# A change to a kernel

A Trainium2 kernel in raw Bass. Each change is traced through the code before it is run; then its result is given, and at the end why.

## The inputs

From the reference program:

~~~python
kernel_name = 'mk_seq_postln_d2_jaxref_r8_b3e881'
~~~

The reference program's inputs, by name, type and shape:

~~~text
L0_attn_x: float32 [16, 256, 128]
L0_attn_time_maa_x: float32 [1, 1, 128]
L0_attn_time_maa_w: float32 [1, 1, 128]
L0_attn_time_maa_k: float32 [1, 1, 128]
L0_attn_time_maa_v: float32 [1, 1, 128]
L0_attn_time_maa_r: float32 [1, 1, 128]
L0_attn_time_maa_g: float32 [1, 1, 128]
L0_attn_time_maa_w1: float32 [128, 160]
L0_attn_time_maa_w2: float32 [5, 32, 128]
L0_attn_time_decay: float32 [1, 1, 128]
L0_attn_time_decay_w1: float32 [128, 64]
L0_attn_time_decay_w2: float32 [64, 128]
L0_attn_W_r: float32 [128, 128]
L0_attn_W_k: float32 [128, 128]
L0_attn_W_v: float32 [128, 128]
L0_attn_W_g: float32 [128, 128]
L0_attn_W_o: float32 [128, 128]
L0_attn_ln_w: float32 [128]
L0_attn_ln_b: float32 [128]
L0_ffn_gate_w: float32 [8, 128]
L0_ffn_w1: float32 [8, 128, 512]
L0_ffn_b1: float32 [8, 512]
L0_ffn_w2: float32 [8, 512, 128]
L0_ffn_b2: float32 [8, 128]
L1_attn_Wq: float32 [128, 128]
L1_attn_Wk: float32 [128, 128]
L1_attn_Wv: float32 [128, 128]
L1_attn_cwq: float32 [128, 4]
L1_attn_cwk: float32 [128, 4]
L1_attn_cwv: float32 [128, 4]
L1_attn_Wb: float32 [128, 4]
L1_attn_Wid: float32 [128, 128]
L1_attn_alpha_id: float32 [4]
L1_attn_firs: float32 [4, 32, 3]
L1_attn_firl: float32 [4, 32, 63]
L1_attn_gW1: float32 [144, 128]
L1_attn_gb1: float32 [128]
L1_attn_gW2: float32 [128, 4]
L1_attn_gb2: float32 [4]
L1_attn_log_temp: float32 [4, 4]
L1_attn_floor_param: float32 [4, 4]
L1_attn_conv_res_logit: float32 [4]
L1_attn_o_norm_w: float32 [32]
L1_attn_Wo: float32 [128, 128]
L1_ffn_gate_w: float32 [128, 8]
L1_ffn_gate_b: float32 [8]
L1_ffn_w1: float32 [8, 128, 512]
L1_ffn_b1: float32 [8, 512]
L1_ffn_w2: float32 [8, 512, 128]
L1_ffn_b2: float32 [8, 128]
~~~

## The kernel

This version passes the check below. Parts that the changes do not touch are left out, as marked.

~~~python
from contextlib import ExitStack
import numpy as np
import concourse.bass as bass
from concourse import mybir
F32 = mybir.dt.float32
U32 = mybir.dt.uint32
I32 = mybir.dt.int32
ALU = mybir.AluOpType
ACT = mybir.ActivationFunctionType
AX_X = mybir.AxisListType.X
P = 128
SEQ = 256
NSEQ = 16
TOK = NSEQ * SEQ
GT = 4
GTOK = GT * P
GSEQ = GTOK // SEQ
NG = TOK // GTOK
# ... lines 19 to 25 left out
NT_TOP1 = TOK // P + NE
most_tiles = lambda rows: (rows + NE * (P - 1)) // P
RT = TOK // P
LT = (RT + NE - 1 + 7) // 8 * 8
class Steps:
    def __init__(self, sem):
        self.sem, self.n = sem, 0
    def restart(self, eng):
        eng.sem_clear(self.sem)
        self.n = 0
    def mark(self, ins):
        ins.then_inc(self.sem, 1)
        self.n += 1
        return self.n
def shape_constants():
    p = np.arange(P)
    c = {}
    j, i = (p % 32)[:, None], np.arange(32)[None, :]
    c["diag"] = np.concatenate([i < j, i >= j], 1)
    c["heads4"] = ((p % 32) // 8)[:, None] == np.arange(4)[None, :]
    c["same8"] = (p // 8)[:, None] == (p // 8)[None, :]
    c["mean8"] = c["same8"] / 8.0
    c["center8"] = np.eye(P) - c["mean8"]
    c["repeat"] = np.concatenate([p[:, None] == 32 * q + (p % 32)[None, :] for q in range(4)], 1)
    c["token"] = p[:, None] + P * np.arange(8)[None, :]
    c["token"][:, GT:] += TOK - GTOK
    c["chunk_token"] = SEQ * (GT * np.arange(GT)[None, :] + p[:, None] // 32) + p[:, None] % 32
    c["region"] = np.broadcast_to(np.arange(8.0) * REGION, (P, 8))
    c["row"] = p[:, None]
    c["tiles"] = np.broadcast_to(np.arange(80.0), (P, 80))
    c["experts"] = np.broadcast_to(np.arange(8.0), (P, 8))
    c["before"] = p[:, None] < p[None, :]
    c["ones"] = np.ones((P, P))
    c["limits"] = np.broadcast_to(np.arange(TOK // P) * float(P), (P, TOK // P))
    c["sel16"] = p[:, None] == (32 * (np.arange(16) // 4) + np.arange(16) % 4)[None, :]
    c["stat"] = np.where(p % 4 == 3, 1.0, 1.0 / 32)[:, None]
    c["ident"] = np.eye(P)
    c["strict"] = -1.0 * (i > j)
    c["incl"] = 1.0 * (i >= j)
    c["eye32"] = i == j
    c["same32"] = (p // 32)[:, None] == (p // 32)[None, :]
    return {k: v.astype(np.float32) for k, v in c.items()}
def constant_columns(first, last):
    at, where = 0, {}
    for k, v in shape_constants().items():
        where[k] = (at, at + v.shape[1])
        at += v.shape[1]
    start, end = where[first][0], where[last][1]
    return {k: (a - start, b - start) for k, (a, b) in where.items() if start <= a and b <= end}, slice(start, end)
def tile_table(v, then, run, C, cnt, over, base, skipped, le, lt, ef, ends, NT, route, s_ends):
    v.tensor_copy(ends[:], run[0:1, :]).then_inc(s_ends, 1)
    then(v.tensor_tensor(cnt[:], run[0:1, :], C["region"][0:1, :], ALU.subtract))
    then(v.tensor_tensor(over[:], cnt[:].unsqueeze(2).broadcast_to([1, NE, TOK // P]),
                         C["limits"][0:1, :].unsqueeze(1).broadcast_to([1, NE, TOK // P]), ALU.is_gt))
    then(v.tensor_reduce(cnt[:], over[:], AX_X, ALU.add))
    v.tensor_copy(base[0][:, 4:], cnt[:])
    then(v.tensor_scalar(skipped[:], cnt[:], -1.0, float(REGION // P), ALU.mult, ALU.add))
    for q in range(3):
        a, b, d = base[q % 2], base[1 - q % 2], 1 << q
        then(v.tensor_tensor(b[:, 4:], a[:, 4:], a[:, 4 - d:4 + NE - d], ALU.add))
    j_of = C["tiles"][0:1, 0:NT]
    then(v.tensor_tensor(le[:], base[1][:, 4:].unsqueeze(1).broadcast_to([1, NT, NE]),
                         j_of.unsqueeze(2).broadcast_to([1, NT, NE]), ALU.is_le))
    v.tensor_reduce(ef[:, 0], le[:], AX_X, ALU.add)
    then(v.tensor_tensor(lt[:], le[:], skipped[:].unsqueeze(1).broadcast_to([1, NT, NE]), ALU.mult))
    then(v.tensor_reduce(ef[:, 1], lt[:], AX_X, ALU.add))
    then(v.tensor_tensor(ef[:, 1], ef[:, 1], j_of, ALU.add))
    then(v.tensor_scalar(ef[:, 0], ef[:, 0], float(NE - 1), None, ALU.min))
    then(v.tensor_scalar(ef[:, 1], ef[:, 1], float(DUMMY), None, ALU.min))
    v.tensor_copy(route["expert"][:], ef[:, 0])
    return v.tensor_copy(route["tile"][:], ef[:, 1])
def end_pads(eng, s_ends, ends, pad, regions, experts, s_pads):
    eng.wait_ge(s_ends, 1)
    for e in experts:
        end = eng.value_load(ends[0:1, e:e + 1], min_val=0, max_val=e * REGION + TOK)
        eng.dma_start(regions[bass.ds(end, P), :], pad[:]).then_inc(s_pads, 16)
def lion_stage(nc, sem, x_in, x_out, w, consts, route):
    where, columns = constant_columns("diag", "ident")
    D_MIX, D_DECAY, NF = 32, 64, 5
    PE8 = P + NE
# ... lines 106 to 114 stand in the diff
            return ctx.enter_context(nc.sbuf_tensor("a_" + name, shape, dt))
        def bank(name, shape=(P, GTOK)):
            return ctx.enter_context(nc.psum_tensor("a_" + name, list(shape), F32))
        con = sb("con", [P, columns.stop - columns.start])
        C = {k: con[:, a:b] for k, (a, b) in where.items()}
        maa = sb("maa", [P, 6])
        maa_w1 = sb("maa_w1", [P, 6 * D_MIX])
        maa_w2 = sb("maa_w2", [P, 2, P])
        dec_w1 = sb("dec_w1", [P, D_DECAY])
        dec_w2 = sb("dec_w2", [D_DECAY, P])
        decay = sb("decay", [P, 1])
        wT = sb("wT", [P, 5, P])
        lnwb = sb("lnwb", [P, 2])
        eps = sb("eps", [P, 2])
        xr = [sb(f"xr{i}", [P, GT, P]) for i in range(2)]
        xp = [sb(f"xp{i}", [P, GSEQ, SEQ + 2]) for i in range(2)]
        dx = sb("dx", [P, GTOK])
        nb = sb("nb", [P, GTOK])
        uf = sb("uf", [P, GTOK])
        ysb = sb("ysb", [P, GTOK])
        Ec = sb("Ec", [P, GSEQ, SEQ + 1])
        power = sb("power", [P, 1])
        vr = sb("vr", [P, GT])
        xin = sb("xin", [P, GTOK])
        hid1 = sb("hid1", [P, GTOK])
        xf = [sb(f"xf{i}", [P, GTOK]) for i in range(NF)]
        hdec = sb("hdec", [P, GTOK])
        ew = sb("ew", [P, GTOK])
        ones = sb("ones", [P, SEQ])
        E = sb("E", [P, 2, GTOK])
        ex = sb("ex", [P, 2, 2, GTOK])
        rk = [sb(f"rk{i}", [P, 4, GTOK]) for i in range(2)]
        kx = sb("kx", [P, 2, GTOK // 32, 4, 32])
        vx = [sb(f"vx{i}", [P, GTOK // 32, P]) for i in range(2)]
        vt = sb("vt", [P, GT, P])
        kt = sb("kt", [P, GT, P])
        st = [sb(f"st{i}", [P, GT, P]) for i in range(2)]
        at = [sb(f"at{i}", [P, 4, 2, P]) for i in range(2)]
        earlier = sb("earlier", [P, 32], U32)
        sq = sb("sq", [P, GTOK])
        sd = sb("sd", [P, GTOK])
        rs = sb("rs", [P, GTOK])
        gs = [sb(f"gs{i}", [P, GTOK]) for i in range(2)]
        th = sb("th", [P, GTOK])
        wv = sb("wv", [P, P])
        ya = sb("ya", [P, GTOK])
        yn = sb("yn", [P, GTOK])
        z = sb("z", [P, GT, P])
        bst = sb("bst", [P, GT, 6])
        mv = sb("mv", [P, GT, 2])
        rsv = sb("rsv", [P, GT])
        xo = [[sb(f"xo{i}{k}", [P, GT, ROW]) for k in range(2)] for i in range(2)]
        gw = sb("gw", [P, NE])
        won = sb("won", [P, P])
        woe = sb("woe", [P, P + NE])
        gsum = sb("gsum", [P, NE])
        xg = [sb(f"xg{i}", [P, GT, NE]) for i in range(2)]
        rl = sb("rl", [P, GT, NE])
        lg = sb("lg", [P, GT, NE])
        top = sb("top", [P, GT, 8])
        tex = sb("tex", [P, GT, 8])
        idx = sb("idx", [P, GT, 8], U32)
        idf = sb("idf", [P, 2, GT])
        pick = sb("pick", [P, 2, GT, NE])
        c0 = sb("c0", [P, 2 + GT, NE])
        c1 = sb("c1", [P, 2 + GT, NE])
        c2 = sb("c2", [P, 1 + GT, NE])
        run = sb("run", [P, NE])
        tok = sb("tok", [P, 2 * GT])
        pl = sb("pl", [P, GT, NE])
        mine = sb("mine", [P, 2, GT, NE])
        pf = sb("pf", [P, 2, GT])
        seat = [sb(f"seat{i}", [P, 2, GT], U32) for i in range(2)]
        se = sb("se", [P, GT])
        pad = sb("pad", [P, ROW])
        cnt = sb("cnt", [1, NE])
        over = sb("over", [1, NE, TOK // P])
        base = [sb(f"base{i}", [1, 4 + NE]) for i in range(2)]
        skipped = sb("skipped", [1, NE])
        le = sb("le", [1, NT_TOP2, NE])
        lt = sb("lt", [1, NT_TOP2, NE])
        ef = sb("ef", [1, 2, NT_TOP2])
        ends = sb("ends", [1, NE], I32)
        S4 = bank("scores", (P, 4, GTOK))
        Y = bank("y_bank")[:, :]
        X0, X1, X2 = [bank(f"free{i}")[:, :] for i in range(3)]
        s_w, s_zero, s_fz = sem("lion_weights_in"), sem("lion_constants_set"), sem("lion_factor_zeros_set")
        s_x = [sem(f"lion_rows_in_{i}") for i in range(2)]
        s_xr = [sem(f"lion_residual_in_{i}") for i in range(2)]
        s_xin = sem("lion_mix_input")
        s_h, s_ht, s_mm = sem("lion_mix_hidden"), sem("lion_mix_tanh"), sem("lion_mix_factors")
        s_xf, s_hd, s_hdt = sem("lion_factor_inputs"), sem("lion_decay_hidden"), sem("lion_decay_tanh")
        s_wd, s_ew = sem("lion_decay_logits"), sem("lion_decay_exp")
# ... lines 208 to 214 stand in the diff
        s_stp, s_st = sem("lion_states"), sem("lion_states_masked")
        s_sc, s_ata, s_atd = sem("lion_scores"), sem("lion_scores_copied"), sem("lion_diagonals_masked")
        s_y, s_sq = sem("lion_y"), sem("lion_y_squared")
        s_wvp, s_wv, s_ln = sem("lion_wv_product"), sem("lion_wv_copied"), sem("lion_norm_weights_halved")
        s_th = sem("lion_gate_tanh")
        s_var, s_sd, s_yn = sem("lion_y_variance"), sem("lion_y_deviation"), sem("lion_y_gated")
        s_o, s_z, s_lsd, s_xo = sem("lion_projected"), sem("lion_sum_stats"), sem("lion_sum_deviation"), sem("lion_rows_ready")
        s_out, s_lnv = [sem(f"lion_rows_out_{i}") for i in range(2)], sem("lion_y_logarithm")
        s_wg, s_wgc, s_xgp = sem("lion_gate_products"), sem("lion_gate_products_copied"), sem("lion_first_gate_sums")
        s_rl, s_top, s_tex, s_pick = sem("lion_gate_logits"), sem("lion_top_shifted"), sem("lion_top_exps"), sem("lion_picks")
        s_cnt, s_slot, s_scat, s_xb = sem("lion_counts"), sem("lion_slots"), [sem(f"lion_rows_scattered_{i}") for i in range(2)], sem("lion_second_rows")
        s_padr, s_ends, s_pads, s_mw = sem("lion_pad_row"), sem("lion_region_ends"), sem("lion_pads_out"), sem("lion_expert_weights_in")
        s_dve, s_pool = sem("lion_vector_steps"), sem("lion_pool_steps")
        by_group = lambda a: a.rearrange("p (j g) -> p g j", g=4)
        block = ctx.enter_context(nc.Block())
        @block.sync
        def _(sp):
            one = lambda rows, n: rows[n]
            load_x = lambda n: sp.dma_start(xp[n % 2][:, :, 1:SEQ + 1], xT_rows[n]).then_inc(s_x[n % 2], 16)
            sp.wait_ge(s_zero, 4)
            load_x(0)
            loads = [(con[:], consts[:, columns]), (maa[:], w["maa"]), (maa_w1[:, 0:NF * D_MIX], w["maa_w1"]),
                     (dec_w1[:], w["dec_w1"]), (dec_w2[:], w["dec_w2"]), (decay[:], w["decay"]),
                     (wT[:], w["wT"]), (woe[:, 0:P], w["wT"][:, 4, :]), (lnwb[:], w["lnwb"]), (gw[:], route["gate_w"])]
            for dst, src in loads:
                sp.dma_start(dst, src).then_inc(s_w, 16)
            for f in range(NF):
                r = D_MIX * f if f < 4 else D_DECAY
                sp.dma_start(maa_w2[r:r + D_MIX, f // 4, :], w["maa_w2"][f]).then_inc(s_w, 16)
            load_x(1)
            for b in range(2):
# ... lines 246 to 269 stand in the diff
                    load_x(2)
                if n and n + 1 < NG:
                    sp.wait_ge(s_z, n)
                    sp.dma_start(xr[(n + 1) % 2][:], x_rows[n + 1]).then_inc(s_xr[(n + 1) % 2], 16)
                if n + 3 < NG:
                    sp.wait_ge(s_sc, 8 * n + 7)
                    load_x(n + 3)
                if n:
                    store_rows(n - 1)
                if n == NG - 3:
                    for dst, src in route["weights"]:
                        sp.dma_start(dst, src).then_inc(s_mw, 16)
            store_rows(NG - 1)
            end_pads(sp, s_ends, ends, pad, route["regions"], range(0, NE // 2), s_pads)
            for b in range(2):
                sp.wait_ge(s_out[b], 16 * (NG // 2))
            sp.wait_ge(s_mw, 16 * len(route["weights"]))
            sp.wait_ge(s_pads, 16 * (1 + NE))
        NZ = 7 + 6 + 2 + 1
        NW = 16 * (10 + NF)
        @block.tensor
        def _(pe):
            mm = nc.tensor.matmul
            def keep_busy(out, a, k):
                for _ in range(k):
                    mm(out[:, 0:a.shape[1]], a[:, 0:P], a, start=True, stop=True, skip_group_check=True)
            pe.wait_ge(s_zero, NZ)
            keep_busy(X2, ones[:], 9)
            pe.wait_ge(s_w, NW)
            pe.wait_ge(s_fz, 1)
            def mix_hidden(k):
                pe.wait_ge(s_xin, k + 1)
                mm(X1, maa_w1[:, 0:P], xin[:], start=True, stop=True).then_inc(s_h, 1)
            def first_factors(k):
                pe.wait_ge(s_ht, k + 1)
                for f, bank_f in enumerate((X0, X1)):
                    rows = slice(D_MIX * f, D_MIX * f + D_MIX)
                    mm(bank_f, maa_w2[rows, 0, :], hid1[rows, :], start=True, stop=True).then_inc(s_mm, 1)
            def next_factors(k):
                if k >= 2:
                    pe.wait_ge(s_lnv, k - 1)
                mm(X2, maa_w2[2 * D_MIX:3 * D_MIX, 0, :], hid1[2 * D_MIX:3 * D_MIX, :], start=True, stop=True).then_inc(s_mm, 1)
                pe.wait_ge(s_xf, NF * k + 1)
                mm(X0, maa_w2[3 * D_MIX:P, 0, :], hid1[3 * D_MIX:P, :], start=True, stop=True).then_inc(s_mm, 1)
            def decay_hidden(k):
                pe.wait_ge(s_xf, NF * k + 2)
                mm(X1[0:D_DECAY, :], dec_w1[:], xf[0][:], start=True, stop=True, skip_group_check=True)
                mm(X1[D_DECAY:P, :], maa_w1[:, P:P + 2 * D_MIX], xin[:], start=True, stop=True,
                   skip_group_check=True).then_inc(s_hd, 1)
            def logits_and_values(k):
                pe.wait_ge(s_hdt, k + 1)
                pe.wait_ge(s_xf, NF * k + 3)
                mm(X2, dec_w2[:], hdec[0:D_DECAY, :], start=True, stop=True).then_inc(s_wd, 1)
                mm(X1, maa_w2[D_DECAY:P, 1, :], hdec[D_DECAY:P, :], start=True, stop=True).then_inc(s_mm, 1)
                pe.wait_ge(s_xf, NF * k + 4)
                for t in range(GT):
                    i = mm(X0[:, t * P:(t + 1) * P], xf[2][:, t * P:(t + 1) * P], wT[:, 2, :], start=True, stop=True)
                i.then_inc(s_v, 1)
            def gate(k):
                if k >= 2:
                    pe.wait_ge(s_z, k - 1)
                mm(X2, wT[:, 3, :], xf[4][:], start=True, stop=True).then_inc(s_g, 1)
            def keys(k):
                pe.wait_ge(s_xf, NF * k + 5)
                mm(X1, wT[:, 1, :], xf[1][:], start=True, stop=True)
                pe.wait_ge(s_vt, k + 1)
                mm(X0, wT[:, 0, :], xf[3][:], start=True, stop=True).then_inc(s_rk, 1)
            def turn_keys(k):
                pe.wait_ge(s_kk, k + 1)
                for t in range(GT):
                    i = nc.tensor.transpose(X1[:, t * P:(t + 1) * P],
                                            rk[k % 2][:, 1 + 2 * (t % 2), t * P:(t + 1) * P], C["ident"])
                i.then_inc(s_ktp, 1)
            def states(k):
                pe.wait_ge(s_kt, k + 1)
                pe.wait_ge(s_gs, k + 1)
                for t in range(GT):
                    i = mm(X2[:, t * P:(t + 1) * P], kt[:, t ^ 1, :], vt[:, t ^ 1, :], start=True, stop=True)
                i.then_inc(s_stp, 1)
            def variance(n):
                pe.wait_ge(s_sq, n + 1)
                if n + 1 < NG:
                    pe.wait_ge(s_st, n + 2)
                mm(X2, C["mean8"], sq[:], start=True, stop=True).then_inc(s_var, 1)
            def project_out(n):
                pe.wait_ge(s_yn, n + 1)
                if n + 2 < NG:
                    pe.wait_ge(s_ew, n + 3)
                for t in range(GT - 1):
                    i = mm(X2[:, t * PE8:(t + 1) * PE8], yn[:, t * P:(t + 1) * P], woe[:], start=True, stop=True)
                i.then_inc(s_o, 1)
            def project_last():
                return mm(S4[:, GT - 1, 320:320 + PE8], yn[:, (GT - 1) * P:GTOK], woe[:], start=True, stop=True,
                          skip_group_check=True)
            def x_logits(out, b):
                for t in range(GT):
                    o = 1 + (t % 2) * P
                    i = mm(out(t), xp[b][:, t // 2, o:o + P], gw[:], start=True, stop=True, skip_group_check=True)
                return i
            def count(out):
                mm(out[:, 0:GT * NE], C["before"], c0[:, 2:].rearrange("p t e -> p (t e)"),
                   start=True, stop=False, skip_group_check=True)
                return mm(out, C["ones"], c2[:].rearrange("p t e -> p (t e)"), start=False, stop=True, skip_group_check=True)
            spare = lambda t: S4[:, t, 320:320 + NE]
            def scores(n, m):
                t, h, b = m // 2, m % 2, n % 2
                if m == 0:
                    pe.wait_ge(s_kd, n + 1)
                if m % 4 == 0:
                    pe.wait_ge(s_kx[m // 4], 2 * n + 2)
                for q in (2 * h, 2 * h + 1):
                    o = (q % 2) * 160
                    for g in range(4):
                        rows = slice(32 * g, 32 * g + 32)
                        mm(S4[:, g, o:o + P - 32 * q], kx[rows, 0, 4 * t + q].rearrange("p h j -> p (h j)"),
                           rk[b][rows, 0, t * P + 32 * q:(t + 1) * P],
                           start=True, stop=True, skip_group_check=True)
                    for g in range(4):
                        rows = slice(32 * g, 32 * g + 32)
                        i = mm(S4[:, g, o + P - 32 * q:o + P + 32], kx[rows, 1, 4 * t + q].rearrange("p h j -> p (h j)"),
                               rk[b][rows, 2, t * P:t * P + 32 * q + 32],
                               start=True, stop=True, skip_group_check=True)
                i.then_inc(s_sc, 1)
            def attend(n, m):
# ... lines 394 to 400 stand in the diff
                if h == 0:
                    d = 2 * (1 - t % 2)
                    mm(Y[:, t * P:(t + 1) * P], st[b][:, t, :], rk[b][:, d, t * P:(t + 1) * P],
                       start=(t == 0), stop=False, skip_group_check=True)
                for q in (2 * h, 2 * h + 1):
                    k = P - 32 * q
                    for g in range(4):
                        i = mm(Y[32 * g:32 * g + 32, t * P + 32 * q:(t + 1) * P], by_group(vx[b][:, 4 * t + q, :])[:, g, :],
                               at[m % 2][:, g, q % 2, 0:k], start=False, stop=False, skip_group_check=True)
                    for g in range(4 if q else 0):
                        i = mm(Y[32 * g:32 * g + 32, t * P:t * P + 32 * q], by_group(vx[b][:, 4 * t + q, :])[:, g, :],
                               at[m % 2][:, g, q % 2, k:P], start=False, stop=(q == 3), skip_group_check=True)
                if m == 7:
                    i.then_inc(s_y, 1)
            def step(n):
                more = n + 1 < NG
                for m in range(2 * GT):
                    if m or n:
                        pe.wait_ge(s_atd, 8 * n + m)
                    if m == 2 and n >= 2:
                        pe.wait_ge(s_pick, n - 1)
                        count(S4[:, 0, 320:320 + NE * (GT + 1)])
                    if m == 5 and n:
                        project_last()
                    if m == 6 and more:
                        x_logits(spare, 1 - n % 2)
                    scores(n, m)
                    if m:
                        attend(n, m - 1)
                    elif n:
                        attend(n - 1, 2 * GT - 1)
                    if m == 0:
                        states(n)
                    if m == 1 and n:
                        variance(n - 1)
                    if more:
                        if m == 0:
                            mix_hidden(n + 1)
                        elif m == 1:
                            first_factors(n + 1)
                        elif m == 2:
                            next_factors(n + 1)
                            decay_hidden(n + 1)
                        elif m == 3:
                            logits_and_values(n + 1)
                        elif m == 5:
                            keys(n + 1)
                        elif m == 6:
                            gate(n + 1)
                        elif m == 7:
                            turn_keys(n + 1)
                    if m == 4 and n:
                        project_out(n - 1)
                    if m == 7 and not more:
                        pe.wait_ge(s_pick, n)
                        count(X1[:, 0:NE * (GT + 1)]).then_inc(s_cnt, 1)
                    if not more:
                        keep_busy(X0, con[:, 0:GTOK], 1)
            nc.tensor.transpose(Y[:, 0:P], wT[:, 2, :], C["ident"]).then_inc(s_wvp, 1)
            nc.tensor.transpose(S4[:, 0, 0:P], wT[:, 4, :], C["ident"]).then_inc(s_wg, 1)
            mix_hidden(0)
            pe.wait_ge(s_wv, 1)
            mm(Y[:, P:2 * P], wv[:], C["center8"], start=True, stop=True).then_inc(s_wvp, 1)
            pe.wait_ge(s_x[0], 16)
            x_logits(lambda t: S4[:, 2, NE * t:NE * t + NE], 0).then_inc(s_xgp, 1)
            first_factors(0)
            pe.wait_ge(s_wgc, 1)
            mm(S4[:, 1, 0:NE], won[:], gw[:], start=True, stop=True, skip_group_check=True)
            mm(S4[:, 1, NE:2 * NE], C["ones"], gw[:], start=True, stop=True,
               skip_group_check=True).then_inc(s_wg, 1)
            next_factors(0)
            decay_hidden(0)
            pe.wait_ge(s_wv, 2)
            pe.wait_ge(s_wgc, 2)
            logits_and_values(0)
            keys(0)
            gate(0)
            turn_keys(0)
            for n in range(NG):
                step(n)
            attend(NG - 1, 2 * GT - 1)
            keep_busy(X0, con[:, 0:GTOK], 1)
            variance(NG - 1)
            keep_busy(X0, con[:, 0:GTOK], 2)
            project_out(NG - 1)
            project_last().then_inc(s_rl, 1)
            pe.wait_ge(s_pick, NG)
            count(X1[:, 0:NE * (GT + 1)]).then_inc(s_cnt, 1)
        @block.gpsimd
        def _(pool):
            own = Steps(s_pool)
            def then(ins):
                pool.wait_ge(s_pool, own.mark(ins))
            for b in range(2):
                nc.gpsimd.memset(xp[b][:, :, 0:1], 0.0).then_inc(s_zero, 1)
                nc.gpsimd.memset(xp[b][:, :, SEQ + 1:SEQ + 2], 0.0).then_inc(s_zero, 1)
            nc.gpsimd.memset(eps[:], 64e-5).then_inc(s_zero, 1)
            nc.gpsimd.memset(power[:], -0.5).then_inc(s_zero, 1)
            nc.gpsimd.memset(ones[:], 1.0).then_inc(s_zero, 1)
            nc.gpsimd.memset(Ec[:, :, 0:1], 0.0).then_inc(s_zero, 1)
            nc.gpsimd.memset(base[0][:, 0:4], 0.0).then_inc(s_zero, 1)
            for a in (c0[:, 0:2], c1[:, 0:2], c2[:, 0:1], pad[:], vr[:], base[1][:, 0:4],
                      maa_w1[:, NF * D_MIX:6 * D_MIX]):
                nc.gpsimd.memset(a, 0.0).then_inc(s_zero, 1)
            def scatter(n, picks=(0, 1)):
                b = n % 2
                pool.wait_ge(s_slot, n + 1)
                for k in picks:
                    for t in range(GT):
                        nc.gpsimd.indirect_dma_start(route["regions"], bass.IndirectOffsetOnAxis(ap=seat[b][:, k, t:t + 1], axis=0),
                                                     xo[b][k][:, t, :], None).then_inc(s_scat[b], 16)
            def norm(n):
                b = n % 2
                pool.wait_ge(s_z, n + 1)
                then(nc.gpsimd.tensor_scalar(vr[:], mv[:, :, 1], LN_EPS, None, ALU.add))
                if n:
                    pool.wait_ge(s_pick, n)
                nc.gpsimd.tensor_tensor(rsv[:], vr[:], power[:].broadcast_to([P, GT]), ALU.pow).then_inc(s_lsd, 1)
                pool.wait_ge(s_lsd, n + 1)
                if n >= 2:
                    pool.wait_ge(s_out[b], 16 * (n // 2))
                    pool.wait_ge(s_scat[b], 32 * GT * (n // 2))
                for t in range(GT):
                    i = nc.gpsimd.tensor_scalar(xo[b][0][:, t, 0:P], z[:, t, :], mv[:, t, 0:1], rsv[:, t:t + 1],
                                                ALU.subtract, ALU.mult)
                i.then_inc(s_xo, 1)
# ... lines 527 to 535 stand in the diff
                    scatter(n - 2)
                if n:
                    nc.gpsimd.drain()
            scatter(NG - 3, (0,))
            norm(NG - 2)
            scatter(NG - 3, (1,))
            nc.gpsimd.drain()
            scatter(NG - 2)
            norm(NG - 1)
            nc.gpsimd.drain()
            scatter(NG - 1)
            for b in range(2):
                pool.wait_ge(s_scat[b], 64 * NG)
        @block.scalar
        def _(act):
            act.wait_ge(s_w, NW)
            act.wait_ge(s_zero, NZ)
            op = nc.scalar.activation
            def spread(n, half):
                for h in range(4):
                    i = op(kx[:, 1, 8 * half:8 * half + 8, h, :],
                           rk[n % 2][:, 3, half * 256:half * 256 + 256].rearrange("p (c j) -> p c j", j=32),
                           ACT.Copy, scale=C["heads4"][:, h:h + 1])
                i.then_inc(s_kx[half], 1)
            def mix_hidden(k):
                act.wait_ge(s_h, k + 1)
                op(hid1[:], X1, ACT.Tanh).then_inc(s_ht, 1)
            def decay_hidden(k):
                act.wait_ge(s_hd, k + 1)
                op(hdec[:], X1, ACT.Tanh).then_inc(s_hdt, 1)
# ... lines 566 to 572 stand in the diff
                op(ew[:], X2, ACT.Exp, bias=decay[:, 0:1]).then_inc(s_ew, 1)
            def decay_factors(k):
                act.wait_ge(s_nf, k + 1)
                op(ex[:, 0, :, :], E[:], ACT.Exp).then_inc(s_ex, 1)
                op(ex[:, 1, :, :], E[:], ACT.Exp, scale=-1.0).then_inc(s_ex, 1)
            def gate(k):
                act.wait_ge(s_g, k + 1)
                op(th[:], X2, ACT.Tanh, scale=0.5).then_inc(s_th, 1)
            def key_rows(k):
                act.wait_ge(s_ktp, k + 1)
                op(kt[:].rearrange("p t c -> p (t c)"), X1, ACT.Copy).then_inc(s_kt, 1)
            def next_spread(k):
                act.wait_ge(s_kk, k + 1)
                spread(k, 0)
            def top_exps(n):
                act.wait_ge(s_top, n + 1)
                op(tex[:], top[:], ACT.Exp).then_inc(s_tex, 1)
            def squares(n):
                act.wait_ge(s_y, n + 1)
                op(ysb[:], Y, ACT.Copy)
                op(sq[:], Y, ACT.Square).then_inc(s_sq, 1)
            def deviation(n):
                nc.scalar.preload_act_table_set("natural_log_exp_and_others")
                act.wait_ge(s_var, n + 1)
                op(sd[:], X2, ACT.Ln, bias=eps[:, 0:1]).then_inc(s_lnv, 1)
                act.wait_ge(s_lnv, n + 1)
                op(rs[:], sd[:], ACT.Exp, scale=-0.5).then_inc(s_sd, 1)
            def step(n):
                more = n + 1 < NG
                for m in range(2 * GT):
                    act.wait_ge(s_sc, 8 * n + m + 1)
                    op(at[m % 2][:], S4[:, :, 0:320].rearrange("p g (q k) -> p g q k", q=2)[:, :, :, 0:P], ACT.Copy
                       ).then_inc(s_ata, 1)
                    if m == 0 and n:
                        squares(n - 1)
                    if m == 1 and n:
                        deviation(n - 1)
                    if m == 2 and n >= 2:
                        top_exps(n - 2)
                    if more:
                        if m == 0:
                            mix_hidden(n + 1)
                        elif m == 2:
                            decay_hidden(n + 1)
                        elif m == 3:
                            decay_exp(n + 1)
                            values(n + 1)
                        elif m == 5:
                            decay_factors(n + 1)
                        elif m == 6:
                            next_spread(n + 1)
                        elif m == 7:
                            gate(n + 1)
                            key_rows(n + 1)
                            spread(n + 1, 1)
                    elif m == 7:
                        top_exps(n - 1)
            act.wait_ge(s_wvp, 1)
            op(wv[:], Y[:, 0:P], ACT.Copy).then_inc(s_wv, 1)
            act.wait_ge(s_wg, 1)
            op(won[:], S4[:, 0, 0:P], ACT.Copy).then_inc(s_wgc, 1)
            mix_hidden(0)
            act.wait_ge(s_wvp, 2)
            op(by_group(wT[:, 2, :]), Y[:, P:2 * P].rearrange("p (g j) -> p g j", g=4), ACT.Copy).then_inc(s_wv, 1)
            act.wait_ge(s_wg, 2)
            act.wait_ge(s_xgp, 1)
            op(woe[:, P:P + NE], S4[:, 1, 0:NE], ACT.Copy)
            op(xg[0][:].rearrange("p t e -> p (t e)"), S4[:, 2, 0:NE * GT], ACT.Copy)
            op(gsum[:], S4[:, 1, NE:2 * NE], ACT.Copy).then_inc(s_wgc, 1)
            decay_hidden(0)
            decay_exp(0)
            values(0)
            decay_factors(0)
            next_spread(0)
            gate(0)
            key_rows(0)
            spread(0, 1)
            for n in range(NG):
                step(n)
            squares(NG - 1)
# ... lines 653 to 656 left out
        def _(dve):
# ... lines 658 to 661 left out
            own = Steps(s_dve)
            x3 = [a[:, :, 1:SEQ + 1] for a in xp]
            seqs = lambda a: a.rearrange("p (s t) -> p s t", s=GSEQ)
            def then(ins):
                dve.wait_ge(s_dve, own.mark(ins))
            def spread(n, half):
# ... lines 668 to 684 left out
            def running_sums(k):
                dve.wait_ge(s_ew, k + 1)
                for s in range(GSEQ):
                    i = own.mark(v.tensor_tensor_scan(Ec[:, s, 1:SEQ + 1], ones[:], ew[:, s * SEQ:(s + 1) * SEQ], 0.0, ALU.mult, ALU.add))
                dve.wait_ge(s_dve, i)
                for d in range(2):
                    for s in range(GSEQ):
                        o, mid = 1 - d, SEQ // 2 + 1 - d
                        i = own.mark(v.tensor_scalar(E[:, d, s * SEQ:(s + 1) * SEQ], Ec[:, s, o:o + SEQ], Ec[:, s, mid:mid + 1],
# ... lines 694 to 726 left out
            def sums(n):
# ... lines 728 to 731 left out
                for t in range(GT):
                    i = own.mark(v.bn_stats(bst[:, t, :], z[:, t, :]))
# ... lines 734 to 738 left out
            def choose(n):
# ... lines 740 to 744 left out
                for t in range(GT):
                    i = own.mark(v.max(top[:, t, :], lg[:, t, :]))
                dve.wait_ge(s_dve, i)
                for t in range(GT):
                    i = own.mark(v.max_index(idx[:, t, :], top[:, t, :], lg[:, t, :]))
# ... lines 750 to 776 left out
            def step(n):
                own.restart(dve)
                more = n + 1 < NG
                for m in range(2 * GT):
# ... lines 781 to 794 left out
                    elif m == 1:
                        spread(n, 1)
# ... lines 797 to 820 left out
                    elif m == 6:
                        if more:
                            scale_r(n + 1)
                            dve.wait_ge(s_kk, n + 2)
                            spread(n + 1, 0)
# ... lines 826 to 836 left out
            own.restart(dve)
# ... lines 838 to 849 left out
            spread(0, 0)
# ... lines 851 to 854 left out
            own.restart(dve)
# ... lines 856 to 864 left out
def expert_stage(nc, sem, tag, regions, dest, route, keep, NT, act_fn, consts, norm, early=()):
    where, columns = constant_columns("ident", "ident")
    NI, U = (NT + 7) // 8, 8
# ... lines 868 to 872 left out
    with ctx:
# ... lines 874 to 878 left out
        to = [sb(f"to{i}", [P, 1], U32) for i in range(U)]
# ... lines 880 to 891 left out
        def s(name):
            return sem(f"{tag}_{name}")
        s_c, s_early = s("identity_in"), s("next_weights_in")
        s_in, s_st = [[s(f"{n}_{i}") for i in range(U)] for n in ("rows_in", "rows_out")]
        s_T, s_xT, s_cur, s_up, s_h, s_dn, s_y = s("tile_transposed"), s("tile_channel_major"), s("tile_weights"), s("up"), s("hidden"), s("down"), s("results")
# ... lines 897 to 908 left out
        def _(sp):
# ... lines 910 to 917 left out
            def body(g, last):
                for u in range(U):
                    if not last:
                        sp.wait_ge(s_y, g * U + u + 1)
# ... lines 922 to 928 left out
        def _(pool):
# ... lines 930 to 945 left out
            def scatter(j, u):
                pool.wait_ge(s_y, j + 1)
                nc.gpsimd.indirect_dma_start(dest, bass.IndirectOffsetOnAxis(ap=to[u][:, 0:1], axis=0), ys[u][:], None,
# ... lines 949 to 958 left out
        def _(pe):
# ... lines 960 to 993 left out
        def _(act):
# ... lines 995 to 1014 left out
        def _(dve):
# ... lines 1016 to 1025 left out
            def result(j, u, g):
# ... lines 1027 to 1030 left out
                if norm:
# ... lines 1032 to 1038 left out
                    v.tensor_copy(to[u][:], xs[u][:, P:P + 1])
# ... lines 1040 to 1042 left out
                v.tensor_copy(to[u][:], xs[u][:, P:P + 1])
                dve.wait_ge(s_b, j + 1)
                v.tensor_scalar(ys[u][:], yb[u % 2][:], xs[u][:, P + 1:P + 2], None, ALU.mult).then_inc(s_y, 1)
            def normed(j, u):
                dve.wait_ge(s_rs, j + 1)
                v.tensor_scalar(ys[u][:], z[u][:], mv[:, u, 0:1], rsv[:, u:u + 1], ALU.subtract, ALU.mult).then_inc(s_y, 1)
# ... lines 1049 to 1082 left out
def delta_project(nc, sem, keep, x_parts, xT_out, v_rows, s_rows, tables, w):
# ... lines 1084 to 1087 left out
    with ctx:
# ... lines 1089 to 1126 left out
        one = lambda rows, n: rows[bass.ds(n, 1)].rearrange("g p t c -> (g p) t c")
# ... lines 1128 to 1132 left out
        def _(sp):
# ... lines 1134 to 1157 left out
            sp.dma_start(v_rows, keep["v"][:].rearrange("p n s c -> p (n s c)")).then_inc(s_blk, 16)
# ... lines 1159 to 1161 left out
        def _(pe):
# ... lines 1163 to 1186 left out
            def step(n, b, r, first, last):
# ... lines 1188 to 1201 left out
                for c in range(GTOK // 32):
                    for h in range(4):
                        rows = slice(32 * h, 32 * h + 32)
# ... lines 1205 to 1218 left out
        def _(pool):
# ... lines 1220 to 1260 left out
        def _(act):
# ... lines 1262 to 1323 left out
        def _(dve):
            v = nc.vector
            own = Steps(s_dve)
# ... lines 1327 to 1329 left out
            def then(ins):
                dve.wait_ge(s_dve, own.mark(ins))
# ... lines 1332 to 1339 left out
            def row_stats(m, b, first=False):
# ... lines 1341 to 1343 left out
                for t in range(GT):
                    i = own.mark(v.bn_stats(bst[:, t, :], part[b][0][:, t, :]))
# ... lines 1346 to 1362 left out
            own.restart(dve)
# ... lines 1364 to 1374 left out
            def step(n, b, r, first, last):
                own.restart(dve)
# ... lines 1377 to 1394 left out
                i = own.mark(v.tensor_tensor(seqs(vb[:]), vs[:, :, 2:SEQ + 2], seqs(beta[:]), ALU.mult))
                dve.wait_ge(s_sd, 2 * n + 2)
                own_kn = own.mark(v.tensor_tensor(kn[:], qk[b][1][:], sd[1][:], ALU.mult))
# ... lines 1398 to 1409 left out
def delta_invert(nc, sem, keep, l_rows, later, loads):
    NB, LAGS = TOK // 32, 3
    ctx = ExitStack()
    with ctx:
# ... lines 1414 to 1427 left out
        def _(sp):
# ... lines 1429 to 1435 left out
        def _(pe):
# ... lines 1437 to 1447 left out
            for k in range(8):
                if k >= 4:
                    pe.wait_ge(s_fc, k - 3)
                for j in range(4):
                    c = 4 * k + j
                    for lag in range(LAGS):
                        for h in range(4):
                            rows = slice(32 * h, 32 * h + 32)
# ... lines 1456 to 1470 left out
        def _(act):
# ... lines 1472 to 1484 left out
            U = keep["A"][:].rearrange("p n s c -> p c (n s)")
# ... lines 1486 to 1489 left out
        def _(dve):
# ... lines 1491 to 1493 left out
            own = Steps(s_dve)
            for j in range(1, 31):
                rows = 31 - j
                for pair in range(2):
                    hh = slice(2 * pair, 2 * pair + 2)
# ... lines 1499 to 1501 left out
                    done[pair] = own.mark(v.tensor_tensor(t, M[:, j + 1:32, hh, j:j + 1].broadcast_to([P, rows, 2, j]),
                                                 M[:, j:j + 1, hh, 0:j].broadcast_to([P, rows, 2, j]), ALU.mult))
                for pair in range(2):
                    hh = slice(2 * pair, 2 * pair + 2)
# ... lines 1506 to 1508 left out
                    done[pair] = own.mark(v.tensor_tensor(out, out, t, ALU.add))
# ... lines 1510 to 1533 left out
def gate_stage(nc, sem, keep, l_rows, v_rows, s_rows, xT_rows, tables, route):
# ... lines 1535 to 1537 left out
    branches = {0: by_chunk(s_rows), 1: by_chunk(l_rows), 3: by_chunk(v_rows)}
    xT_chunks = by_chunk(xT_rows)
    ctx = ExitStack()
    with ctx:
# ... lines 1542 to 1609 left out
        S, I, Z, W = [bank(name) for name in ("small", "identity", "sum", "wu_xy")]
# ... lines 1611 to 1640 left out
        tiles = [slice(t * P, (t + 1) * P) for t in range(GT)]
        quad = [slice(32 * h, 32 * h + 32) for h in range(4)]
        seqs = [slice(0, HALF), slice(HALF, NSEQ)]
        @block.sync
        def _(sp):
# ... lines 1646 to 1682 left out
        def _(pe):
# ... lines 1684 to 1896 left out
        def _(pool):
            op = nc.gpsimd
            own = Steps(s_pool)
            def then(ins):
                pool.wait_ge(s_pool, own.mark(ins))
# ... lines 1902 to 1978 left out
        def _(act):
# ... lines 1980 to 2105 left out
        def _(dve):
            v = nc.vector
            own = Steps(s_dve)
            def then(ins):
                dve.wait_ge(s_dve, own.mark(ins))
# ... lines 2111 to 2117 left out
            own.restart(dve)
# ... lines 2119 to 2149 left out
            def sum_stats(n):
                dve.wait_ge(s_pj, n + 1)
                dve.wait_ge(s_z3, n + 1)
                for t in range(GT):
                    own.mark(v.bn_stats(bst[:, t, :], zread(t)))
                own.mark(v.tensor_copy(raw8[:, 0:3], Z[:, 0:3 * ZC].rearrange("p (j c) -> p j c", c=ZC)[:, :, P:ZC]))
# ... lines 2156 to 2161 left out
            def best(n):
# ... lines 2163 to 2167 left out
                for t in range(GT):
                    i = own.mark(v.max(top[:, t, :], rl[:, t, :]))
                dve.wait_ge(s_dve, i)
                for t in range(GT):
                    i = own.mark(v.max_index(idx[:, t, :], top[:, t, :], rl[:, t, :]))
# ... lines 2173 to 2205 left out
            for n in range(NG):
                own.restart(dve)
# ... lines 2208 to 2252 left out
            own.restart(dve)
# ... lines 2254 to 2265 left out
def delta_stage(nc, sem, held, x_parts, xT_rows, l_rows, v_rows, s_rows, tables, later, loads, w):
    with ExitStack() as ctx:
# ... lines 2268 to 2271 left out
        delta_project(nc, sem, keep, x_parts, xT_rows, v_rows, s_rows, tables, w)
# ... lines 2273 to 2343 left out
def block_program(nc, ins, out, scratch):
    pick = lambda tag: {k[2:]: v for k, v in ins.items() if k.startswith(tag + "_")}
# ... lines 2346 to 2348 left out
        def sem(name):
            sems.append(nc.alloc_semaphore(name=name))
            return sems[-1]
# ... lines 2352 to 2355 left out
    scratch_rows = lambda name, shape: nc.dram_tensor(name, shape, F32, kind="Internal").ap()
# ... lines 2357 to 2360 left out
    l_rows, v_rows, s_rows = [scratch_rows(name, (P, TOK)) for name in ("long_rows", "value_rows", "short_rows")]
# ... lines 2362 to 2367 left out
    with outer, ExitStack() as ctx:
        space = ctx.enter_context(nc.sbuf_tensor("space", [P, 3 * TOK], F32))
        keep, route = expert_tables(nc, ctx, "d", pick("d"), regions_d, NT_TOP1, space[:])
        with ExitStack() as inner:
# ... lines 2372 to 2375 left out
            stage(delta_stage, held, [x1, chosen[0:TOK], chosen[TOK:]], xT_rows, l_rows, v_rows, s_rows, tables, later, loads,
                  pick("c"))
            stage(gate_stage, held, l_rows, v_rows, s_rows, xT_rows, later, route)
        stage(expert_stage, "d", regions_d, out, route, keep, most_tiles(TOK), ACT.Gelu, ins["consts"], True)
def kernel(**inputs):
# ... lines 2381 to 2388 left out
    for name, a in laid.items():
        a = np.ascontiguousarray(a)
        arrays["in_" + name] = a
        ins[name] = nc.dram_tensor("in_" + name, a.shape, mybir.dt.from_np(a.dtype), kind="ExternalInput").ap()
    out = nc.dram_tensor("out_rows", (TOK, P), F32, kind="ExternalOutput").ap()
    scratch = [nc.dram_tensor(f"rows_{i}", (TOK, P), F32, kind="Internal").ap() for i in range(5)]
    for tag, topk in (("b", 2), ("d", 1)):
        scratch += [[nc.dram_tensor(f"{name}_{tag}{i}", (LT * P, P), F32, kind="Internal").ap() for i in range(topk)]
# ... lines 2397 to 2400 left out
~~~

## The check

Each version is built for the chip and then run in the instruction-level simulator with its race detector on. The run must end, and the outputs must be finite and agree with the reference within bounds. A version can fail by a data race, a semaphore race, a deadlock, NaN or inf, wrong values, a read of memory that it has not written, or a refusal by the build. The simulator fills memory that was never written with NaN and refuses most reads of bytes that still belong to an earlier tile. The race detector takes semaphore waits and drains, with what follows from them, as order. Queue order serves between TensorE's matmuls and transposes, except in the row-tile case below; on another engine it does not order a compute instruction's write after an earlier compute instruction's read, whatever the distance. It also counts as data races, when nothing orders them, two engines on one PSUM bank and 32-partition quadrant, reads included; two matmuls from different row tiles of one tiling mode into one bank and quadrant; and two Pool instructions in which different Q7 cores both read or both write the same 16 partitions, the cores being counted from each operand's start partition. A wait on an engine's compute instruction covers its earlier compute instructions. Most reads of SBUF or PSUM bytes last written under another tensor's name are refused, padding included.

## Change 1, to the kernel above

~~~diff
--- before.py
+++ after.py
@@ -106,9 +106,6 @@
     x_rows = x_in.rearrange("(g t p) c -> g p t c", t=GT, p=P)
     o_rows = x_out.rearrange("(g t p) c -> g p t c", t=GT, p=P)
     xT_rows = w["xT"].rearrange("p (g s t) -> g p s t", s=GSEQ, t=SEQ)
-    v_dram = nc.dram_tensor("lion_values", (2 * GTOK, P), F32, kind="Internal").ap()
-    v_rows = v_dram.rearrange("(b t p) c -> b p t c", b=2, p=P)
-    v_chunks = v_dram.rearrange("(b m j) c -> b j m c", b=2, j=32)
     ctx = ExitStack()
     with ctx:
         def sb(name, shape, dt=F32):
@@ -208,7 +205,7 @@
         s_nf, s_ex = sem("lion_running_sums"), sem("lion_decay_factors")
         s_rk, s_g, s_gs = sem("lion_r_k_projected"), sem("lion_gate_projected"), sem("lion_gate_silu")
         s_v, s_vt = sem("lion_v_projected"), sem("lion_v_rows")
-        s_vd, s_vxp = [[sem(f"lion_v_{n}_{i}") for i in range(2)] for n in ("stored", "spread")]
+        s_vxp = sem("lion_v_spread")
         s_vz = sem("lion_v_zeros_set")
         s_kk, s_kd, s_ktp, s_kt = sem("lion_keys_scaled"), sem("lion_r_scaled"), sem("lion_keys_transposed"), sem("lion_key_rows")
         s_kx = [sem(f"lion_keys_spread_{i}") for i in range(2)]
@@ -246,24 +243,10 @@
                 sp.dma_start(xr[b][:], x_rows[b]).then_inc(s_xr[b], 16)
             sp.wait_ge(s_padr, 1)
             sp.dma_start(route["regions"][DUMMY * P:DUMMY * P + P], pad[:]).then_inc(s_pads, 16)
-            def spread_values(n):
-                b = n % 2
-                sp.wait_ge(s_vt, n + 1)
-                sp.dma_start(v_rows[b], vt[:]).then_inc(s_vd[b], 16)
-                if n >= 2:
-                    sp.wait_ge(s_y, n - 1)
-                sp.wait_ge(s_vd[b], 16 * (n // 2) + 16)
-                for h in range(4):
-                    own = slice(32 * h, 32 * h + 32)
-                    sp.dma_start(vx[b][own, :, own], v_chunks[b][:, :, own]).then_inc(s_vxp[b], 16)
             def store_rows(n):
                 sp.wait_ge(s_xo, n + 1)
                 sp.dma_start(o_rows[n], xo[n % 2][0][:, :, 0:P]).then_inc(s_out[n % 2], 16)
-            sp.wait_ge(s_vz, 2)
-            spread_values(0)
             for n in range(NG):
-                if n + 1 < NG:
-                    spread_values(n + 1)
                 if n == 0:
                     sp.wait_ge(s_xf, NF)
                     sp.wait_ge(s_xgp, 1)
@@ -394,7 +377,7 @@
                 t, h, b = m // 2, m % 2, n % 2
                 if m == 0:
                     pe.wait_ge(s_st, n + 1)
-                    pe.wait_ge(s_vxp[b], 64 * (n // 2) + 64)
+                    pe.wait_ge(s_vxp, 4 * n + 4)
                     if n:
                         pe.wait_ge(s_sq, n)
                 pe.wait_ge(s_atd, 8 * n + m + 1)
@@ -527,9 +510,23 @@
                 pool.wait_ge(s_xo, n + 1)
                 nc.gpsimd.tensor_copy(xo[b][1][:, :, 0:P], xo[b][0][:, :, 0:P]).then_inc(s_xb, 1)
                 pool.wait_ge(s_xb, n + 1)
+            def spread_values(n):
+                pool.wait_ge(s_vt, n + 1)
+                if n >= 2:
+                    pool.wait_ge(s_y, n - 1)
+                for h in range(4):
+                    own = slice(32 * h, 32 * h + 32)
+                    to = vx[n % 2][own, :, own].rearrange("p (t q) c -> p t q c", q=4)
+                    for q in range(4):
+                        i = nc.gpsimd.tensor_copy(to[:, :, q, :], vt[32 * q:32 * q + 32, :, own])
+                    i.then_inc(s_vxp, 1)
+                    pool.wait_ge(s_vxp, 4 * n + h + 1)
             for b in range(2):
                 nc.gpsimd.memset(vx[b][:], 0.0).then_inc(s_vz, 1)
+            pool.wait_ge(s_vz, 2)
+            spread_values(0)
             for n in range(NG - 1):
+                spread_values(n + 1)
                 if n:
                     norm(n - 1)
                 if n >= 2:
@@ -566,7 +563,7 @@
             def values(k):
                 act.wait_ge(s_v, k + 1)
                 if k:
-                    act.wait_ge(s_vd[(k - 1) % 2], 16 * ((k - 1) // 2) + 16)
+                    act.wait_ge(s_vxp, 4 * k)
                 op(vt[:].rearrange("p t c -> p (t c)"), X0, ACT.Copy).then_inc(s_vt, 1)
             def decay_exp(k):
                 act.wait_ge(s_wd, k + 1)
~~~

### Trace

1. The diff, in order:
- Hunk 1 removes the DRAM tensor `lion_values` and its views `v_rows` and `v_chunks`.
- Hunk 2 turns four semaphores, `s_vd[2]` and `s_vxp[2]`, into one `s_vxp`.
- Hunk 3 removes `spread_values` from SP, with its waits on `s_vt`, `s_y`, `s_vd` and `s_vz`.
- Hunk 4 makes PE `attend(n,0)` wait for `s_vxp` 4n+4.
- Hunk 5 adds Pool copies from `vt` to `vx` with increments and waits on `s_vxp`, before `norm(n - 1)`.
- Hunk 6 makes ACT `values(k)` wait for `s_vxp` 4k before it rewrites `vt`.

2. Names. The changed lines cover each printed use of `s_vd`, `v_rows`, `v_chunks` and indexed `s_vxp` inside `lion_stage`. The slice named `own` is local to the new function, so the `own = Steps(s_pool)` that `then` closes over keeps its value. `to` is local too.

3. Indices. The old path stored `vt[p,t,c]` at DRAM row 128t+p, and chunk m, row j is 32m+j. With p = 32q+j that is m = 4t+q. The old result was `vx[32h+j, 4t+q, own] = vt[32q+j, t, own]`. The new target `vx[n % 2][own, :, own]` is [32,16,32] and splits to [32,4,4,32]. Then `to[:, :, q, :]` is [32,4,32], partitions from 32h, and the source `vt[32q:32q+32, :, own]` is [32,4,32]. For h=2, q=1, t=3: `vx[64+j, 13, 64:96]` receives `vt[32+j, 3, 64:96]`, as before. All 16 chunks and all four diagonal blocks are written, in fp32 on both sides.

4. Legality. Both operands are in SBUF, so the rule of the Trainium skill's "GPSIMD Engine Reference" that GpSimd cannot touch PSUM is respected. Start partitions are 0, 32, 64 or 96, and dim 0 steps one row while later dims stay inside it. The input and output may start at different partitions. The check counts cores from each operand's start, so an offset between the two is a form it accounts for. No new buffer is allocated.

5. Can two Pool instructions collide across cores? Each copy spans 32 partitions: the first core takes the first 16 of each operand, the second the next 16. Within one h, all four copies write 32h..32h+31 with the same core split. Their reads are at 0, 32, 64 and 96, all disjoint. Between two h, q=0 again reads 0..31, but `pool.wait_ge(s_vxp, 4 * n + h + 1)` stands between. Around them are 128-partition instructions, where partition 32 belongs to another core. The `vx` memsets come before `pool.wait_ge(s_vz, 2)`, and that wait covers the earlier memsets too. `norm(n-1)` follows the wait for 4(n+1)+4. In the previous trip, `norm` ends on `pool.wait_ge(s_xb, n + 1)`; scatters follow, then `nc.gpsimd.drain()` for n>=1. Trip 0 has no `norm` and goes from one waited spread to the next. Every boundary has a wait or a drain.

6. Does the increment on q=3 cover q=0..2? The check says a wait on an engine's compute instruction covers its earlier compute instructions. The values run 1..4 for n=0, 5..8 for n=1 and 29..32 for n=7. Only Pool increments, and it waits after each, so no value can be met by a different increment.

7. RAW and WAR on `vt`. `spread_values(k)` waits `s_vt` k+1, set by ACT's copy of group k. ACT's `values(k)` waits `s_vxp` 4k, the end of spread k-1; for k=1 that is 4. The other reader, PE `states(k-1)` in step k-1 at m=0, is issued before `logits_and_values(k)` at m=3, whose `s_v` ACT awaits. That orders it.

8. WAR and RAW on `vx`. Spread 2 rewrites `vx[0]` after `s_y` 1, set by the last matmul of `attend(0,7)`. Spread 7 rewrites `vx[1]` after `s_y` 6, which is the end of group 5. PE waits for 4n+4: 4 at group 0, 32 at group 7. The zero blocks off the diagonal come from the memsets, which are earlier Pool work awaited through `s_vz`, so the PE wait covers them.

9. Can Pool's order close a cycle? In trip n it needs `s_y` n (PE step n, m=0) and `s_vt` n+2 (ACT step n, m=3). After that `norm(n-1)` needs `s_z` n, from sums that follow `project_out(n-1)` at PE m=4. Nothing before PE m=3 can therefore require that norm. ACT `values(n+1)` needs spread n, which opened Pool trip n-1. At step n, m=2, `s_pick` n-1 concerns group n-2, whose norm ran in trip n-1 after data of step n-1. Slot work for n-2 may need the scatter of n-4, from trip n-2. PE in step n+1, m=1 needs spread n+1, at the head of trip n. Startup: of Pool's work `values(0)` needs only memsets, the memsets being issued ahead of Pool's first blocking wait. The loop ends at n=6 with spread 7. Some DVE waits are left out, but the printed dependencies run forward.

10. Did the removed SP waits protect anything else? `load_x(2)` used to stand behind `s_vt` 2. It rewrites `xp[0]`. It retains `s_xf` NF=5, the end of DVE's factors for group 0, and `s_xgp` 1, PE's reads for the gate. Both uses of group 0 are closed, and earlier waits on `s_x[0]` 16 precede those signals. The next group's mixing input is reached late in step 0; the key work that follows PE's `keys(1)` there carries `s_vt` 2 already.

11. `load_x(n+3)` keeps `s_sc` 8n+7. PE issued `keys(n+1)` with its `s_vt` n+2 wait at m=5, and `x_logits` on that buffer at m=6 precedes `scores(n,6)`. The order is at least as strong as the removed one. Residual loads retain `s_z` n, row stores retain `s_xo`, the pad store retains `s_padr`. The `s_vz` wait on SP served only the removed DMAs into `vx`.

12. Weighing. The riskiest new access is Pool's 32-partition copy beside 128-partition Pool work and under PE's reads of `vx`. It is closed by the wait after each h, by `s_vz`, `s_xb` and the drain, and by PE's `s_vxp, 4 * n + 4`. Buffer reuse is closed by `s_y, n - 1` and ACT's `4 * k`. What is left is doubt about DVE waits in omitted lines. The forecast is a pass.

Verdict before the run: it passes the check (chance of passing: 84 in 100).

### Result

The version passed the check. It also gave the right result on a Trainium2 chip.

## Why change 1 passed

A near version failed with a data race:

~~~text
RaceCondition: Serialization hazard (Pool instruction with Q7 core 0 reading SBUF partitions 32-47 then Pool instruction with Q7 core 2 reading SBUF partitions 32-47): the earlier instruction is Pool instruction #68 and engine Pool is only synchronized with Pool instructions through #54 when the current instruction issues; two Q7 cores both reading, or both writing, the same 16 SBUF partitions at the same time can corrupt data and hang the Pool engine (seen on trn2 hardware). Make the Pool engine wait for the earlier instruction's completion before it issues the current one.
Earlier instruction:
[cut]
~~~

From that version to this one:

~~~diff
--- before.py
+++ after.py
@@ -378,5 +378,5 @@
                 if m == 0:
                     pe.wait_ge(s_st, n + 1)
-                    pe.wait_ge(s_vxp, n + 1)
+                    pe.wait_ge(s_vxp, 4 * n + 4)
                     if n:
                         pe.wait_ge(s_sq, n)
@@ -520,5 +520,6 @@
                     for q in range(4):
                         i = nc.gpsimd.tensor_copy(to[:, :, q, :], vt[32 * q:32 * q + 32, :, own])
-                i.then_inc(s_vxp, 1)
+                    i.then_inc(s_vxp, 1)
+                    pool.wait_ge(s_vxp, 4 * n + h + 1)
             for b in range(2):
                 nc.gpsimd.memset(vx[b][:], 0.0).then_inc(s_vz, 1)
@@ -563,5 +564,5 @@
                 act.wait_ge(s_v, k + 1)
                 if k:
-                    act.wait_ge(s_vxp, k)
+                    act.wait_ge(s_vxp, 4 * k)
                 op(vt[:].rearrange("p t c -> p (t c)"), X0, ACT.Copy).then_inc(s_vt, 1)
             def decay_exp(k):
~~~

The weak place is the seam between the new 32-partition copies and Pool's 128-partition work. By the settled rule, cores are counted from the operand's start. A copy with q=1 reads `vt[32:64, ...]`, so core 0 reads partitions 32-47. An operand starting at partition 0 and spanning 128 has core 2 there.

The copies cannot produce the message among themselves, since each uses only cores 0 and 1. The later instruction is therefore a wider one. It is likely the first `tensor_scalar` of `norm`, reading `mv[:, :, 1]` right after `spread_values(n + 1)`; the message is cut before it names the pair.

The near version had no Pool wait on `s_vxp`. Its one increment per group told PE and ACT, but Pool stayed "only synchronized with Pool instructions through #54" while #68 could still be running.

Here `pool.wait_ge(s_vxp, 4 * n + h + 1)` follows each four copies, so all 16 are complete before `norm` starts. In the other direction, `pool.wait_ge(s_xb, n + 1)` and `nc.gpsimd.drain()` separate wide work from the next spread. PE's `4 * n + 4` and ACT's `4 * k` match four increments per group.

The trace in hindsight. The forecast was right. Step 5 decided it: it counted cores from each operand's start, saw that in 128-partition instructions "partition 32 belongs to another core", and closed the boundaries by waits and the drain. Recounted: s_vxp runs 1..4 for group 0 and 29..32 for group 7; spread 7 waits for `s_y` 6, the end of group 5. Step 9 rested partly on left-out DVE waits, and step 10 on left-out factor code. The passing run settles the doubt about a cycle there, and the check found no race on these inputs. The chip result was reported right as well.

To carry over. When Pool gains instructions on partition slices, count Q7 cores from each operand's start against neighbouring full-width Pool instructions, and look for a Pool wait or drain at both boundaries; a semaphore that only other engines await does not order Pool with itself, unless Pool then waits for something those engines do after it.
